# A change to a kernel

A Trainium2 kernel in raw Bass. Each change is traced through the code before it is run; then its result is given, and at the end why.

## The inputs

The reference program's inputs, by name, type and shape:

~~~text
L0_attn_x: float32 [16, 256, 256]
L0_attn_w_q: float32 [256, 256]
L0_attn_b_q: float32 [256]
L0_attn_w_k: float32 [256, 256]
L0_attn_b_k: float32 [256]
L0_attn_w_v: float32 [256, 256]
L0_attn_b_v: float32 [256]
L0_attn_w_g: float32 [256, 256]
L0_attn_b_g: float32 [256]
L0_attn_w_o: float32 [256, 256]
L0_attn_b_o: float32 [256]
L0_attn_gn_weight: float32 [256]
L0_attn_gn_bias: float32 [256]
L0_ffn_router_w: float32 [8, 256]
L0_ffn_gate_up_proj: float32 [8, 256, 1024]
L0_ffn_down_proj: float32 [8, 512, 256]
L0_ffn_shared_gate_w: float32 [256, 512]
L0_ffn_shared_up_w: float32 [256, 512]
L0_ffn_shared_down_w: float32 [512, 256]
~~~

## The kernel

This version passes the check below. Parts that the changes do not touch are left out, as marked.

~~~python
from contextlib import ExitStack
import numpy as np
import concourse.bass as bass
from concourse import mybir
F32 = mybir.dt.float32
F32R = mybir.dt.float32r
I32 = mybir.dt.int32
ALU = mybir.AluOpType
ACT = mybir.ActivationFunctionType
X = mybir.AxisListType.X
P = 128
SEQS, SEQ, D = 16, 256, 256
HEADS = 8
HD = D // HEADS
HALF = HD // 2
PAIRS = SEQS // 2
TOK = 2 * SEQ
TILES = TOK // P
NTILE = SEQS * SEQ // P
KT = D // P
EXPERTS, FF = 8, 512
# ... lines 22 to 27 stand in the diff
SEATS = (EXPERTS - 1) * TOKENS + SLOTS * P
SEAT = 3
EPS = 1e-5
N_IN = 8
ROUTE = 13
PASSES = ((0, 0), (0, 1), (1, 0))
def build(nc, x, w_q, b_q, w_k, b_k, w_v, b_v, w_g, b_g, w_o, b_o, gn_w, gn_b, router_w,
          gate_up, down, sh_gate, sh_up, sh_down, x_t, rotation, squares, token_seats, free_seats, out):
    ctx = ExitStack()
    with ctx:
        def scratch(name, shape, dt=F32):
            return nc.dram_tensor(name, shape, dt, kind="Internal").ap()
        def f32(ap):
# ... lines 41 to 47 stand in the diff
        ident = sb("ident", [P, P])
        causal = sb("causal", [P, P])
        before = sb("before", [P, P])
        ones = sb("ones", [P, P])
        priority = sb("priority", [P, EXPERTS])
        slot_no = sb("slot_no", [P, SLOTS])
# ... lines 54 to 64 left out
        mean_b = sb("mean_b", [P, HEADS])
        wo = sb("wo", [P, KT, D])
# ... lines 67 to 86 stand in the diff
        logits = sb("logits", [P, TILES, EXPERTS])
        top = sb("top", [P, TILES])
# ... lines 89 to 98 left out
        zero = sb("zero", [P, EXPERTS])
        region = sb("region", [P, EXPERTS])
        seat = sb("seat", [P, SLOTS, SEAT], I32)
        places = ExitStack()
        with places:
            p_sb = tensors(places)
            wsgu = p_sb("wsgu", [P, 2, 2, KT, FF], F32R)
            x_res = p_sb("x_res", [P, TILES, D])
            x1T = p_sb("x1T", [P, 2, KT, TOK], F32R)
            x1 = p_sb("x1", [P, TILES, D])
# ... lines 109 to 125 left out
        sb = tensors(ctx)
        w_dn = sb("w_dn", [P, EXPERTS, FT, D])
# ... lines 128 to 138 left out
        sb = tensors(ctx)
# ... lines 140 to 148 left out
            lgT = e_sb("lgT", [EXPERTS, TOK])
        xz = sb("xz", [P, ROWS, 2 * D])
# ... lines 151 to 164 left out
        duo = [ctx.enter_context(nc.psum_tensor(f"duo{i}", [P, 2, 512], F32)) for i in range(4)]
# ... lines 166 to 177 left out
        def new(name):
            return ctx.enter_context(nc.semaphore(name))
        class sig:
# ... lines 181 to 229 left out
            x1_out = new("x1_out")
# ... lines 231 to 233 left out
            gu_ps = new("gu_ps")
# ... lines 235 to 237 left out
            lgT_ok = new("lgT_ok")
            lg_ps = new("lg_ps")
            lg_ok = new("lg_ok")
            dn_ps = new("dn_ps")
            zs_ok = new("zs_ok")
            zs_out = new("zs_out")
            zero_ok = new("zero_ok")
            zrow_out = new("zrow_out")
            free_out = new("free_out")
            route = new("route")
            hot_ok = new("hot_ok")
            rank_ps = new("rank_ps")
            place_ok = new("place_ok")
            pow_ok = new("pow_ok")
            pow1_ok = new("pow1_ok")
            score_ok = new("score_ok")
            ids_ok = new("ids_ok")
            scat = new("scat")
            plan = new("plan")
            plan_ok = new("plan_ok")
            egu_in = [new(f"egu_in{e}") for e in range(EXPERTS)]
            edn_in = new("edn_in")
            ew_hi = new("ew_hi")
            ew_lo = new("ew_lo")
            ew_lo2 = new("ew_lo2")
            xsT_ps = new("xsT_ps")
            xsT_hi = new("xsT_hi")
            xsT_lo = new("xsT_lo")
# ... lines 266 to 274 left out
            lne2_ok = new("lne2_ok")
            lnr2_ok = new("lnr2_ok")
# ... lines 277 to 290 stand in the diff
            return dram.rearrange("(t q p) d -> t p q d", q=q, p=P)[t]
        def seat_wait(eng, s):
            eng.wait_ge(sig.seat_in[s % TURNS], 16 * (s // TURNS + 1))
        def rows_wait(eng, s):
            eng.wait_ge(sig.xz_in[s % ROWS], 16 * (s // ROWS + 1))
        def one(t):
            return slice(t, t + 1) if isinstance(t, int) else bass.ds(t, 1)
        def spread(vector, n=D):
            return bass.AP(vector.tensor, 0, [[0, P], [1, n]])
        def over(ap, n):
            return bass.AP(ap.tensor, ap.offset, [list(ap.ap[0]), [0, n], *[list(a) for a in ap.ap[1:]]])
        def each(ap, n):
            return bass.AP(ap.tensor, ap.offset, [*[list(a) for a in ap.ap], [0, n]])
        block = ctx.enter_context(nc.Block())
        @block.sync
        def _(sp):
# ... lines 307 to 325 left out
            sp.dma_start(x_res[:, :, :], tile_rows(x, 0, TILES)).then_inc(sig.xres_in, 16)
# ... lines 327 to 330 left out
            sp.dma_start(slot_no[:, :], squares[:, 4 * P + EXPERTS:4 * P + EXPERTS + SLOTS]).then_inc(sig.r_in, 16)
# ... lines 332 to 335 left out
            sp.dma_start(seat_d, free_seats).then_inc(sig.free_out, 16)
# ... lines 337 to 341 left out
            def step(t):
                if t and has(t + 1):
                    sp.wait_ge(sig.xT_lo, KT * (t + 1))
                    sp.dma_start(x_in[:, :, :], x_t[t + 1].rearrange("p (k n) -> p k n", k=KT)).then_inc(sig.xin, 16)
                if has(t - 2):
# ... lines 347 to 354 stand in the diff
                    sp.wait_ge(sig.g_ps, KT * PAIRS)
                    gate_up_in(0)
# ... lines 357 to 360 left out
                    gate_up_in(5)
                if t == PAIRS:
# ... lines 363 to 374 stand in the diff
                if s >= TURNS:
                    seat_wait(sp, s - TURNS)
# ... lines 377 to 389 stand in the diff
        def _(act):
            def k_rows(w):
                return w.rearrange("(k p) n -> p k n", p=P)
# ... lines 393 to 437 left out
            def gate_act(t):
                for k in range(KT):
                    act.wait_ge(sig.bias_in, 16 * 2)
                    act.wait_ge(sig.g_ps, KT * t + k + 1)
                    act.wait_ge(sig.yT_ok, at(KT * (t - 1)))
                    nc.scalar.activation(gateT[:, t % 2, k, :], duo[1][:, k, :], ACT.Silu, bias=bias_g[:, k:k + 1])\
                        .then_inc(sig.gate_ok, 1)
            def logits_copy(f):
                act.wait_ge(sig.lgT_ps, f + 1)
                act.wait_ge(sig.lg_ps, f)
                nc.scalar.activation(lgT[:, :], x1_duo(f)[0:EXPERTS, 0, :], ACT.Copy).then_inc(sig.lgT_ok, 1)
            def shared_act(f, j):
                act.wait_ge(sig.gu_ps, 2 * FT * f + 2 * j + 1)
                act.wait_ge(sig.h_ok, at(FT * f + j - 1))
                nc.scalar.activation(s_act[:, j % 2, :], duo[j % 2][:, 0, :], ACT.Silu).then_inc(sig.sact_ok, 1)
            def y_scaled(a):
                for k in range(KT):
# ... lines 455 to 457 left out
                    nc.scalar.activation(yT[:, k, :], duo[3][:, k, :], ACT.Identity, bias=norm_b[:, k:k + 1],
                                         scale=norm_w[:, k:k + 1]).then_inc(sig.yT_n, 1)
# ... lines 460 to 466 stand in the diff
                    nc.scalar.activation(x1_of(f)[:, q, :], x_res[:, q, :], ACT.Identity, bias=nmr[:, q:q + 1],
                                         scale=ln_r[:, q:q + 1]).then_inc(sig.x1_ok, 1)
# ... lines 469 to 487 left out
            for t in range(1, PAIRS + 2):
# ... lines 489 to 522 left out
                if has(f):
# ... lines 524 to 535 left out
                    shared_act(f, 3)
                    if t == PAIRS:
# ... lines 538 to 553 stand in the diff
                    act.wait_ge(sig.eg_ps, at(2 * s))
                    nc.scalar.activation(xsT[:, 0, :, :], duo[3][:, 0, 0:D].rearrange("p (k n) -> p k n", k=KT),
                                         ACT.Copy).then_inc(sig.xsT_hi, 1)
            rows_hi(0)
            for s in range(SLOTS):
# ... lines 559 to 561 left out
                nc.scalar.activation(e_act[:, :], duo[s % 2][:, 0, :], ACT.Silu, scale=f32(seat[:, s, :])[:, 2:3])\
# ... lines 563 to 567 left out
                nc.scalar.activation(ehT[:, :, :], duo[2][:, 0, :].rearrange("p (f n) -> p f n", f=FT), ACT.Copy)\
                    .then_inc(sig.ehT_ok, 1)
        @block.gpsimd
        def _(pool):
            nc.gpsimd.memset(minus_half[:, :], -0.5).then_inc(sig.zero_ok, 1)
            nc.gpsimd.memset(minus_one[:, :], -1.0).then_inc(sig.zero_ok, 1)
            nc.gpsimd.memset(inv_e[:, :], float(np.exp(-1.0))).then_inc(sig.zero_ok, 1)
            nc.gpsimd.memset(y[0:1, 0:2, :], 0.0).then_inc(sig.zero_ok, 1)
# ... lines 576 to 582 stand in the diff
                nc.gpsimd.tensor_tensor(turned[:, g, :, :], turned[:, g, :, :], swapped[:, g, :, :], ALU.add)\
                    .then_inc(sig.turned_ok, 1)
            def group_rstd(a):
                pool.wait_ge(sig.var_ok, 2 * a + 2)
                nc.gpsimd.tensor_scalar(var_e[:, :], var[:, :], EPS, None, ALU.add).then_inc(sig.eps_ok, 1)
# ... lines 588 to 593 left out
            def residual(a):
                pool.wait_ge(sig.c_in, 16 * 4)
                pool.wait_ge(sig.xres_in, 16 * (a + 1))
                nc.gpsimd.tensor_tensor(x_res[:, :, :], x_res[:, :, :], over(bias_o[:, :], TILES),
                                        ALU.add).then_inc(sig.xb_ok, 1)
            def norm_scales(f):
                pool.wait_ge(sig.mv_ok, TILES * (f + 1))
                nc.gpsimd.tensor_scalar(ln_e[:, :], mv[:, :, 1], EPS, None, ALU.add).then_inc(sig.lne_ok, 1)
                nc.gpsimd.tensor_tensor(nm[:, :], mv[:, :, 0], minus_one[:, :], ALU.mult).then_inc(sig.nm_ok, 1)
# ... lines 603 to 608 left out
                nc.gpsimd.tensor_tensor(nmr[:, :], nm[:, :], ln_r[:, :], ALU.mult).then_inc(sig.nmr_ok, 1)
            def expert_rest(e, n):
# ... lines 611 to 617 stand in the diff
                nc.gpsimd.tensor_copy(stage[:, :, 0:2], seats[:, TILES * p:TILES * p + TILES, 0:2])\
                    .then_inc(sig.ids_ok, 1)
                pool.wait_ge(sig.route, ROUTE * p + 2)
                nc.gpsimd.tensor_tensor(powed[:, :], inv_e[:, :], top[:, :], ALU.pow).then_inc(sig.pow_ok, 1)
                pool.wait_ge(sig.pow_ok, p + 1)
                nc.gpsimd.tensor_scalar(powed1[:, :], powed[:, :], 1.0, None, ALU.add).then_inc(sig.pow1_ok, 1)
# ... lines 624 to 635 stand in the diff
                    norm_scales(f)
# ... lines 637 to 639 left out
                if has(a):
                    group_rstd(a)
# ... lines 642 to 660 stand in the diff
                pool.wait_ge(sig.of_ok, s + 1)
                if s:
                    pool.wait_ge(sig.out_done, 16 * s)
                pool.indirect_dma_start(out, bass.IndirectOffsetOnAxis(ap=seat[:, s, 1:2], axis=0),
                                        of[:, s % OUTS, :], None).then_inc(sig.out_done, 16)
            def slot_rstd(s):
                b = slice(s % 2, s % 2 + 1)
                pool.wait_ge(sig.mv2_ok, s + 1)
                nc.gpsimd.tensor_scalar(ln2_e[:, b], mv2[:, s % 2, 1:2], EPS, None, ALU.add).then_inc(sig.lne2_ok, 1)
                pool.wait_ge(sig.lne2_ok, s + 1)
                if s > 1:
# ... lines 672 to 686 stand in the diff
                    gather(s + 3)
                if is_slot(s - 2):
# ... lines 689 to 694 stand in the diff
                for k in range(KT):
                    dve.wait_ge(sig.xT_hi, KT * t + k + 1)
                    nc.vector.tensor_tensor(xT_of(t)[:, 1, k, :], x_in[:, k, :], f32(xT_of(t)[:, 0, k, :]), ALU.subtract)\
                        .then_inc(sig.xT_lo, 1)
            def products(t, s):
# ... lines 700 to 703 left out
                for f, to in enumerate((turned, cross)):
                    last = nc.vector.scalar_tensor_tensor(
# ... lines 706 to 709 left out
                last.then_inc(sig.prod_ok, 1)
            def swap(t, g):
                dve.wait_ge(sig.prod_ok, 4 * t + 2 * g + 2)
                dve.wait_ge(sig.turned_ok, at(2 * (t - 1) + g + 1))
                nc.vector.stream_shuffle(swapped[:, g, :, :], cross[:, g, :, :],
                                         [(i + HALF) % HD for i in range(HD)]).then_inc(sig.swap_ok, 1)
            def masked(a, quad):
                for j in range(2 * quad, 2 * quad + 2):
                    dve.wait_ge(sig.s_off, 8 * a + j + 1)
                    dve.wait_ge(sig.av_ps, at(4 * a + j // 2 - 1))
                    src = sim_duo(a, j)[:, :, :].rearrange("p h (b q) -> p h b q", q=P)[:, :, 0:3:2, :]
                    mask = bass.AP(causal[:, :].tensor, 0, [[P, P], [0, 2], [0, 2], [1, P]])
                    nc.vector.tensor_tensor(sims[:, j % 4, :, 0::2, :], src, mask, ALU.mult).then_inc(sig.s_diag, 1)
            def v_biased(t):
                for i in range(2):
                    dve.wait_ge(sig.v_ps, 2 * t + i + 1)
                    dve.wait_ge(sig.av_ps, 4 * t)
                    nc.vector.tensor_tensor(v[:, 2 * i:2 * i + 2, :], duo[0][:, i, :].rearrange("p (q n) -> p q n", q=2),
                                            over(bias_v[:, :], 2), ALU.add).then_inc(sig.v_ok, 1)
            def x1_lo(f):
                for k in range(KT):
                    dve.wait_ge(sig.x1T_hi, KT * f + k + 1)
                    nc.vector.tensor_tensor(x1T[:, 1, k, :], x1_duo(f)[:, k, :], f32(x1T[:, 0, k, :]), ALU.subtract)\
                        .then_inc(sig.x1T_lo, 1)
            def variance(a):
                for i in range(2):
                    dve.wait_ge(sig.sq_ok, 2 * a + i + 1)
                    dve.wait_ge(sig.eps_ok, a)
                    nc.vector.tensor_reduce(var[:, 16 * i:16 * i + 16],
                                            retT[:, i, :].rearrange("p (h d) -> p h d", d=HD), X, ALU.add)\
# ... lines 740 to 746 stand in the diff
                    nc.vector.tensor_tensor(
                        y[:, 2 * i:2 * i + 2, :].rearrange("p q (h d) -> p (q h) d", d=HD),
                        duo[3][:, i, :].rearrange("p (h d) -> p h d", d=HD),
                        each(rstd[:, 16 * i:16 * i + 16], HD), ALU.mult)\
# ... lines 751 to 757 left out
            def shared_product(f, j):
                dve.wait_ge(sig.gu_ps, 2 * FT * f + 2 * j + 2)
                dve.wait_ge(sig.sact_ok, FT * f + j + 1)
                dve.wait_ge(sig.dn_ps, 2 * f)
                nc.vector.tensor_tensor(hT[:, j, :], duo[j % 2][:, 1, :], s_act[:, j % 2, :], ALU.mult)\
                    .then_inc(sig.h_ok, 1)
            def shared_sum(p, i):
                dve.wait_ge(sig.dn_ps, 2 * p + i + 1)
                dve.wait_ge(sig.x1_ok, TILES * (p + 1))
                dve.wait_ge(sig.zs_out, 16 * p)
# ... lines 768 to 779 left out
            def statistics(p):
                for q in range(TILES):
                    dve.wait_ge(sig.z_ok, 2 * p + q // 2 + 1)
                    nc.vector.bn_stats(stats[:, q, :], x_res[:, q, :]).then_inc(sig.st_ok, 1)
# ... lines 784 to 788 left out
            def expert_lo(e, n):
                dve.wait_ge(sig.ew_hi, n)
                nc.vector.tensor_tensor(w_gu[:, e, :, :].bitcast(F32R), w_gu[:, e, :, :], f32(w_gu_hi[:, e, :, :]),
                                        ALU.subtract).then_inc(sig.ew_lo, 1)
            def later_weights_lo():
                for n, (lo_, raw_, hi_) in enumerate((
                        (wsgu[:, :, 1, :, :], raw_gu[:, :, :, :], wsgu[:, :, 0, :, :]),
# ... lines 796 to 841 stand in the diff
                nc.vector.tensor_copy(logits[:, :, :], x1_duo(p)[:, 1, 0:TILES * EXPERTS].rearrange("p (q e) -> p q e", e=EXPERTS))\
                    .then_inc(sig.route, 1)
                dve.wait_ge(sig.route, at(ROUTE * p + 1))
                dve.wait_ge(sig.pow_ok, at(p))
                nc.vector.tensor_reduce(top[:, :], logits[:, :, :], X, ALU.max).then_inc(sig.route, 1)
                dve.wait_ge(sig.route, at(ROUTE * p + 2))
                nc.vector.tensor_tensor(hot[:, :, :], logits[:, :, :], each(top[:, :], EXPERTS), ALU.is_equal)\
                    .then_inc(sig.route, 1)
                dve.wait_ge(sig.route, at(ROUTE * p + 3))
                nc.vector.tensor_tensor(ranked[:, :, :], hot[:, :, :], over(priority[:, :], TILES), ALU.mult)\
                    .then_inc(sig.route, 1)
                dve.wait_ge(sig.route, at(ROUTE * p + 4))
                nc.vector.tensor_reduce(first_of[:, :], ranked[:, :, :], X, ALU.max).then_inc(sig.route, 1)
                dve.wait_ge(sig.route, at(ROUTE * p + 5))
                nc.vector.tensor_tensor(hot[:, :, :], ranked[:, :, :], each(first_of[:, :], EXPERTS), ALU.is_equal)\
                    .then_inc(sig.hot_ok, 1)
                nc.vector.tensor_copy(start[:, 0, :], start[:, TILES, :]).then_inc(sig.route, 1)
            def find_seats(p):
                dve.wait_ge(sig.rank_ps, at(p + 1))
                totals = x1_duo(p)[:, 1, 2 * TILES * EXPERTS:3 * TILES * EXPERTS].rearrange("p (q e) -> p q e", e=EXPERTS)
                ranks = x1_duo(p)[:, 1, TILES * EXPERTS:2 * TILES * EXPERTS].rearrange("p (q e) -> p q e", e=EXPERTS)
                for q in range(TILES):
                    dve.wait_ge(sig.route, at(ROUTE * p + 6 + q))
                    nc.vector.tensor_tensor(start[:, q + 1, :], start[:, q, :], totals[:, q, :], ALU.add)\
                        .then_inc(sig.route, 1)
                dve.wait_ge(sig.route, at(ROUTE * p + 10))
                nc.vector.tensor_tensor(spot[:, :, :], ranks, start[:, 0:TILES, :], ALU.add).then_inc(sig.route, 1)
                dve.wait_ge(sig.route, at(ROUTE * p + 11))
                dve.wait_ge(sig.hot_ok, at(p + 1))
                nc.vector.tensor_tensor(spot[:, :, :], spot[:, :, :], hot[:, :, :], ALU.mult).then_inc(sig.route, 1)
                dve.wait_ge(sig.route, at(ROUTE * p + 12))
                nc.vector.tensor_reduce(place[:, :], spot[:, :, :], X, ALU.add).then_inc(sig.route, 1)
                dve.wait_ge(sig.route, at(ROUTE * p + 13))
                dve.wait_ge(sig.scat, at(16 * TILES * p))
                nc.vector.tensor_copy(place_i[:, :], place[:, :]).then_inc(sig.place_ok, 1)
# ... lines 877 to 912 left out
            for t in range(1, PAIRS + 2):
# ... lines 914 to 945 left out
                elif t == PAIRS:
                    variance(a)
                    x1_lo(f)
                    expert_lo(0, 3)
                elif has(a):
                    x1_lo(f)
                    variance(a)
# ... lines 953 to 959 stand in the diff
                        choose(f)
                    shared_product(f, 1)
                    group_norm(a)
                    if t == PAIRS:
                        choose(f)
                        gated(a)
                    shared_product(f, 2)
                    find_seats(f)
# ... lines 968 to 976 left out
                    if t == PAIRS:
                        expert_lo(1, 4)
# ... lines 979 to 982 left out
                if has(f):
                    shared_sum(f, 0)
                    if t == PAIRS:
                        x1_lo(a)
# ... lines 987 to 993 stand in the diff
                if is_slot(s):
                    dve.wait_ge(sig.xsT_hi, at(s + 1))
                    nc.vector.tensor_tensor(xsT[:, 1, :, :], duo[3][:, 0, 0:D].rearrange("p (k n) -> p k n", k=KT),
                                            f32(xsT[:, 0, :, :]), ALU.subtract).then_inc(sig.xsT_lo, 1)
            def slot_act(s):
# ... lines 999 to 1002 left out
                nc.vector.scalar_tensor_tensor(out=eh[:, :], in0=duo[s % 2][:, 1, :], scalar=f32(seat[:, s, :])[:, 2:3],
                                               in1=e_act[:, :], op0=ALU.mult, op1=ALU.mult).then_inc(sig.eh_ok, 1)
            def slot_sum(s):
                dve.wait_ge(sig.ed_ps, s + 1)
                rows_wait(dve, s)
# ... lines 1008 to 1015 left out
            def slot_norm(s):
                dve.wait_ge(sig.mv2_ok, s + 1)
                dve.wait_ge(sig.lnr2_ok, s + 1)
                nc.vector.tensor_scalar(of[:, s % OUTS, :], of[:, s % OUTS, :], mv2[:, s % 2, 0:1],
                                        ln2_r[:, s % 2:s % 2 + 1], ALU.subtract, ALU.mult).then_inc(sig.of_ok, 1)
            shared_sum(PAIRS - 1, 1)
            rows_lo(0)
            for s in range(SLOTS + 2):
                if is_slot(s):
                    slot_act(s)
                rows_lo(s + 1)
                if is_slot(s - 2):
# ... lines 1028 to 1033 stand in the diff
            def three(out_, left, right, kt, start=True, stop=True):
                for k in range(kt):
                    for n, (a, b) in enumerate(PASSES):
                        last = mm(out_, left(a, k), right(b, k), start=start and k == 0 and n == 0,
                                  stop=stop and k == kt - 1 and n == len(PASSES) - 1)
                return last
            def project(t, s):
# ... lines 1041 to 1044 left out
                elif s < 2:
                    pe.wait_ge(sig.prod_ok, 4 * (t - 1) + 2)
                    pe.wait_ge(sig.z_ok, at(2 * (t - 2) + s + 1))
# ... lines 1048 to 1051 left out
            def similarities(a, quad):
# ... lines 1053 to 1060 left out
                for kb in range(2):
                    key = SEQ * b + P * kb
                    for i in range(4):
# ... lines 1064 to 1067 left out
                        last = mm(sim_duo(a, j)[:, i % 2, SEQ * kb:SEQ * kb + SEQ - P * kb],
# ... lines 1069 to 1072 left out
            def values(a, n):
# ... lines 1074 to 1081 left out
                for kb in range(2):
                    for i in range(4):
# ... lines 1084 to 1086 left out
                        last = mm(duo[2][HD * i:HD * (i + 1), g, lo:SEQ * (b + 1)],
# ... lines 1088 to 1091 left out
            def v_project(t):
# ... lines 1093 to 1096 left out
                for q in range(TILES):
                    last = three(duo[0][:, q // 2, D * (q % 2):D * (q % 2 + 1)],
# ... lines 1099 to 1108 left out
            def ret_transposes(a):
# ... lines 1110 to 1114 left out
                for g in range(2):
                    for q in range(TILES):
                        last = nc.tensor.transpose(duo[3][:, q // 2, D * (q % 2) + P * g:D * (q % 2) + P * (g + 1)],
                                                   retT[:, g, q * P:(q + 1) * P], ident[:, :])
                last.then_inc(sig.rn_ps, 1)
            def x1_transposes(f):
# ... lines 1121 to 1125 left out
                for k in range(KT):
                    for q in range(TILES):
                        last = nc.tensor.transpose(x1_duo(f)[:, k, q * P:(q + 1) * P],
# ... lines 1129 to 1137 left out
            def gate_up_shared(f, j, i):
                if i == 0:
                    if j < 2:
# ... lines 1141 to 1147 left out
                        else:
                            pe.wait_ge(sig.h_ok, FT * f)
                    else:
                        pe.wait_ge(sig.h_ok, FT * f + j - 1)
                three(duo[j % 2][:, i, :], lambda part, k: wsgu[:, i, part, k, j * P:(j + 1) * P],
                      lambda part, k: x1T[:, part, k, :], KT).then_inc(sig.gu_ps, 1)
            def logits_transposes(f):
                pe.wait_ge(sig.lgT_ok, f + 1)
                for q in range(TILES):
                    last = nc.tensor.transpose(x1_duo(f)[:, 1, q * EXPERTS:(q + 1) * EXPERTS],
                                               lgT[:, q * P:(q + 1) * P], ident[0:EXPERTS, 0:EXPERTS])
                last.then_inc(sig.lg_ps, 1)
            def rank(f):
                pe.wait_ge(sig.hot_ok, f + 1)
                w = TILES * EXPERTS
                flat = hot[:, :, :].rearrange("p t e -> p (t e)")
                mm(x1_duo(f)[:, 1, w:2 * w], before[:, :], flat, start=True, stop=True)
                mm(x1_duo(f)[:, 1, 2 * w:3 * w], ones[:, :], flat, start=True, stop=True).then_inc(sig.rank_ps, 1)
            def y_transposes(a):
                pe.wait_ge(sig.rn_ok, 2 * (a + 1))
                for k in range(KT):
# ... lines 1169 to 1174 stand in the diff
                        last = mm(duo[2][:, q // 2, D * (q % 2):D * (q % 2 + 1)], hT[:, n, q * P:(q + 1) * P],
                                  wsd[:, n, :], start=(n == 0), stop=(n == FT - 1))
                    return last
                if half == 0:
                    if f == PAIRS - 1:
                        pe.wait_ge(sig.zs_ok, 2 * f)
                    else:
                        pe.wait_ge(sig.route, ROUTE * f + 11)
                    pe.wait_ge(sig.h_ok, FT * (f + 1) - 1)
                    down_part(0, range(FT - 1))
                    down_part(2, range(FT - 1))
                    pe.wait_ge(sig.h_ok, FT * (f + 1))
                    down_part(0, [FT - 1])
# ... lines 1188 to 1193 stand in the diff
                pe.wait_ge(sig.yT_ok, KT * (a + 1))
                for q in range(TILES):
                    for k in range(KT):
                        last = mm(duo[3][:, q // 2, D * (q % 2):D * (q % 2 + 1)], yT[:, k, q * P:(q + 1) * P],
                                  wo[:, k, :], start=(k == 0), stop=(k == KT - 1))
                    if q % 2:
                        last.then_inc(sig.o_ps, 1)
# ... lines 1201 to 1204 left out
            for t in range(1, PAIRS + 2):
# ... lines 1206 to 1230 left out
                if has(f):
# ... lines 1232 to 1234 left out
                        logits_transposes(f)
                    gate_up_shared(f, 0, 1)
# ... lines 1237 to 1244 stand in the diff
                    gate_up_shared(f, 2, 0)
                    gate_up_shared(f, 2, 1)
                    if t <= PAIRS:
                        rank(f)
# ... lines 1249 to 1254 left out
                if has(f):
                    shared_down(f, 0)
                    if t == PAIRS:
                        x1_transposes(a)
# ... lines 1259 to 1278 stand in the diff
                if s > 1:
                    pe.wait_ge(sig.eh_ok, s - 1)
                e = expert_of(s)
                for half in range(2):
                    three(duo[s % 2][:, half, :], lambda part, k: xsT[:, part, k, :],
                          lambda part, k: gu_flat[part][:, bass.ds(e * (KT * 2 * FF) + (k * 2 + half) * FF, FF)],
                          KT).then_inc(sig.eg_ps, 1)
            def slot_down(s):
# ... lines 1287 to 1289 left out
                else:
                    pe.wait_ge(sig.edn_in, 16 * EXPERTS)
                e = expert_of(s)
                for f in range(FT):
                    last = mm(duo[2][:, 1, 0:D], ehT[:, f, :], dn_flat[:, bass.ds(e * (FT * D) + f * D, D)],
                              start=(f == 0), stop=(f == FT - 1))
                last.then_inc(sig.ed_ps, 1)
            def slot_hidden(s):
                pe.wait_ge(sig.eh_ok, s + 1)
                if s:
                    pe.wait_ge(sig.ehT_ok, s)
# ... lines 1301 to 1310 stand in the diff
                slot_transposes(s + 1)
                if is_slot(s - 1):
# ... lines 1313 to 1318 stand in the diff
    xs_ = np.linspace(start, stop, HALF, dtype=f)
    theta = (f(1.0) / np.power(f(10000.0), xs_)).astype(f)
# ... lines 1321 to 1377 left out
~~~

## The check

Each version is built for the chip and then run in the instruction-level simulator with its race detector on. The run must end, and the outputs must be finite and agree with the reference within bounds. A version can fail by a data race, a semaphore race, a deadlock, NaN or inf, wrong values, a read of memory that it has not written, or a refusal by the build. The simulator fills memory that was never written with NaN and refuses most reads of bytes that still belong to an earlier tile. The race detector takes semaphore waits and drains, with what follows from them, as order. Queue order serves between TensorE's matmuls and transposes, except in the row-tile case below; on another engine it does not order a compute instruction's write after an earlier compute instruction's read, whatever the distance. It also counts as data races, when nothing orders them, two engines on one PSUM bank and 32-partition quadrant, reads included; two matmuls from different row tiles of one tiling mode into one bank and quadrant; and two Pool instructions in which different Q7 cores both read or both write the same 16 partitions, the cores being counted from each operand's start partition. A wait on an engine's compute instruction covers its earlier compute instructions. Most reads of SBUF or PSUM bytes last written under another tensor's name are refused, padding included.

## Change 1, to the kernel above

~~~diff
--- before.py
+++ after.py
@@ -22,6 +22,7 @@
 FT = FF // P
 SLOTS = NTILE + EXPERTS - 1
 TOKENS = SEQS * SEQ
+EARLY = NTILE - TILES - (EXPERTS - 1)
 ROWS = 5
 OUTS = 4
 TURNS = 8
@@ -41,7 +42,6 @@
             return ap.bitcast(F32)
         def tensors(stack):
             return lambda name, shape, dt=F32: stack.enter_context(nc.sbuf_tensor(name, shape, dt))
-        x1_d = scratch("x1_d", [TOKENS + 1, D])
         xz_d = scratch("xz_d", [TOKENS + 1, 2 * D])
         seat_d = scratch("seat_d", [SEATS, SEAT], I32)
         sb = tensors(ctx)
@@ -67,20 +67,23 @@
         wsd = sb("wsd", [P, FT, D])
         with ExitStack() as gates:
             gateT = tensors(gates)("gateT", [P, 2, KT, TOK])
+        x1_last = sb("x1_last", [P, TILES, D])
         count = sb("count", [P, EXPERTS])
         count_up = sb("count_up", [P, EXPERTS], I32)
         slots_i = sb("slots_i", [P, EXPERTS], I32)
         slots_f = sb("slots_f", [P, EXPERTS])
         slot_end = sb("slot_end", [P, EXPERTS])
         skip = sb("skip", [P, EXPERTS])
-        passed = sb("passed", [P, SLOTS, EXPERTS - 1])
-        skipped = sb("skipped", [P, SLOTS, EXPERTS - 1])
+        early_end = sb("early_end", [P, EXPERTS])
+        early_n = sb("early_n", [P, EXPERTS])
+        passed = sb("passed", [P, EARLY, EXPERTS - 1])
+        skipped = sb("skipped", [P, EARLY, EXPERTS - 1])
         slot_e = sb("slot_e", [P, SLOTS])
         slot_ei = sb("slot_ei", [P, SLOTS], I32)
         slot_r = sb("slot_r", [P, SLOTS])
         slot_row = sb("slot_row", [P, SLOTS])
         slot_ri = sb("slot_ri", [P, SLOTS], I32)
-        rest = sb("rest", [P, 4 * TOK - 2 * SLOTS * (EXPERTS - 1) - 5 * SLOTS - 6 * EXPERTS])
+        rest = sb("rest", [P, 2 * TOK - 2 * EARLY * (EXPERTS - 1) - 5 * SLOTS - 8 * EXPERTS])
         seats = sb("seats", [P, NTILE, SEAT], I32)
         stage = sb("stage", [P, TILES, SEAT], I32)
         place_i = sb("place_i", [P, TILES], I32)
@@ -277,14 +280,13 @@
             of_ok = new("of_ok")
             seat_in = [new(f"seat_in{i}") for i in range(TURNS)]
             xz_in = [new(f"xz_in{i}") for i in range(ROWS)]
-            x_only_in = [new(f"x_only_in{i}") for i in range(2)]
             out_done = new("out_done")
         def at(value):
             return max(value, 0)
         def has(i):
             return 0 <= i < PAIRS
         def x1_of(p):
-            return x_res if p == PAIRS - 1 else x1
+            return x1_last if p == PAIRS - 1 else x1
         def is_slot(s):
             return 0 <= s < SLOTS
         def tile_rows(dram, t, q):
@@ -347,8 +349,6 @@
                     sp.wait_ge(sig.x1_ok, TILES * (t - 1))
                     if has(t - 1):
                         sp.dma_start(x_res[:, :, :], tile_rows(x, t - 1, TILES)).then_inc(sig.xres_in, 16)
-                    sp.dma_start(tile_rows(x1_d[0:TOKENS, :], t - 2, TILES), x1_of(t - 2)[:, :, :])\
-                        .then_inc(sig.x1_out, 16)
                     sp.dma_start(tile_rows(xz_d[0:TOKENS, 0:D], t - 2, TILES), x1_of(t - 2)[:, :, :])\
                         .then_inc(sig.x1_out, 16)
                 if t == PAIRS - 1:
@@ -363,12 +363,17 @@
                     sp.wait_ge(sig.s_ps, 8 * PAIRS)
                     gate_up_in(2)
                 if t == PAIRS + 1:
+                    down_in(4)
                     sums_out(t - 3)
+                    sp.wait_ge(sig.x1_out, 16 * PAIRS)
+                    down_in(7)
                 if has(t - 2) and t < PAIRS:
                     sums_out(t - 2)
             def sums_out(p):
                 sp.wait_ge(sig.zs_ok, 2 * (p + 1))
                 sp.dma_start(tile_rows(xz_d[0:TOKENS, D:2 * D], p, TILES), zs[:, :, :]).then_inc(sig.zs_out, 16)
+            def down_in(e):
+                sp.dma_start(w_dn[:, e, :, :], down[e].rearrange("(k p) n -> p k n", p=P)).then_inc(sig.edn_in, 16)
             for t in range(PAIRS + 2):
                 step(t)
             def seat_load(s):
@@ -377,13 +382,18 @@
                 row = sp.value_load(slot_ri[0:1, one(s)], min_val=0, max_val=SEATS - P)
                 sp.dma_start(seat[:, s, :], seat_d[bass.ds(row, P), :]).then_inc(sig.seat_in[s % TURNS], 16)
             sp.wait_ge(sig.plan_ok, 2)
+            sp.wait_ge(sig.scat, 16 * (NTILE - TILES))
+            for s in range(5):
+                seat_load(s)
+            sp.wait_ge(sig.gu_ps, 2 * FT * PAIRS)
+            down_in(5)
+            down_in(6)
+            sums_out(PAIRS - 1)
+            for s in range(5, EARLY):
+                seat_load(s)
+            sp.wait_ge(sig.plan_ok, 4)
             sp.wait_ge(sig.scat, 16 * NTILE)
-            for s in range(4):
-                seat_load(s)
-            sums_out(PAIRS - 1)
-            sp.wait_ge(sig.x1_out, 32 * PAIRS)
-            sp.dma_start(w_dn[:, 4, :, :], down[4].rearrange("(k p) n -> p k n", p=P)).then_inc(sig.edn_in, 16)
-            for s in range(4, SLOTS):
+            for s in range(EARLY, SLOTS):
                 seat_load(s)
             sp.wait_ge(sig.out_done, 16 * SLOTS)
         @block.scalar
@@ -460,7 +470,7 @@
             def first_norm(f):
                 act.wait_ge(sig.nmr_ok, f + 1)
                 if x1_of(f) is x1:
-                    act.wait_ge(sig.x1_out, 32 * f)
+                    act.wait_ge(sig.x1_out, 16 * f)
                     act.wait_ge(sig.x1T_ps, f)
                     act.wait_ge(sig.zs_ok, 2 * f)
                 for q in range(TILES):
@@ -538,16 +548,9 @@
                         expert_hi(4)
                 if has(a) and t < PAIRS:
                     y_scaled(a)
-            def down_in(first_, after):
-                for e in range(first_, after):
-                    act.dma_start(w_dn[:, e, :, :], down[e].rearrange("(k p) n -> p k n", p=P))\
-                        .then_inc(sig.edn_in, 16)
             act.wait_ge(sig.gu_ps, 2 * FT * PAIRS)
-            down_in(0, 4)
-            down_in(5, 7)
-            act.wait_ge(sig.x1_out, 32 * (PAIRS - 1))
-            act.wait_ge(sig.zs_ok, 2 * (PAIRS - 1))
-            down_in(7, 8)
+            for e in range(4):
+                act.dma_start(w_dn[:, e, :, :], down[e].rearrange("(k p) n -> p k n", p=P)).then_inc(sig.edn_in, 16)
             def rows_hi(s):
                 if is_slot(s):
                     act.wait_ge(sig.xsT_ps, at(s + 1))
@@ -576,7 +579,6 @@
             pool.wait_ge(sig.zero_ok, 4)
             pool.dma_start(xz_d[TOKENS:TOKENS + 1, :], y[0:1, 0:2, :].rearrange("p q d -> p (q d)"))\
                 .then_inc(sig.zrow_out, 16)
-            pool.dma_start(x1_d[TOKENS:TOKENS + 1, :], y[0:1, 0, :]).then_inc(sig.zrow_out, 16)
             def turn(t, g):
                 pool.wait_ge(sig.swap_ok, 2 * t + g + 1)
                 pool.wait_ge(sig.prod_ok, 4 * t + 2 * g + 2)
@@ -611,7 +613,7 @@
                 pool.wait_ge(sig.ew_hi, n)
                 nc.gpsimd.tensor_tensor(w_gu[:, e, :, :].bitcast(F32R), w_gu[:, e, :, :], f32(w_gu_hi[:, e, :, :]),
                                         ALU.subtract).then_inc(sig.ew_lo2, 1)
-            def take_seats(p):
+            def seat_scores(p):
                 pool.wait_ge(sig.scat, 16 * TILES * p)
                 pool.wait_ge(sig.free_out, 16)
                 pool.wait_ge(sig.r_in, 16 * N_IN)
@@ -624,12 +626,17 @@
                 pool.wait_ge(sig.pow1_ok, p + 1)
                 nc.gpsimd.tensor_tensor(f32(stage[:, :, :])[:, :, 2], powed1[:, :], minus_one[:, :], ALU.pow)\
                     .then_inc(sig.score_ok, 1)
-                pool.wait_ge(sig.ids_ok, p + 1)
-                pool.wait_ge(sig.score_ok, p + 1)
-                pool.wait_ge(sig.place_ok, p + 1)
+            def seat_scatter(p, q):
+                if q == 0:
+                    pool.wait_ge(sig.ids_ok, p + 1)
+                    pool.wait_ge(sig.score_ok, p + 1)
+                    pool.wait_ge(sig.place_ok, p + 1)
+                pool.indirect_dma_start(seat_d, bass.IndirectOffsetOnAxis(ap=place_i[:, q:q + 1], axis=0),
+                                        stage[:, q, :], None).then_inc(sig.scat, 16)
+            def take_seats(p):
+                seat_scores(p)
                 for q in range(TILES):
-                    pool.indirect_dma_start(seat_d, bass.IndirectOffsetOnAxis(ap=place_i[:, q:q + 1], axis=0),
-                                            stage[:, q, :], None).then_inc(sig.scat, 16)
+                    seat_scatter(p, q)
             for t in range(PAIRS + 2):
                 a, f = t - 1, t - 2
                 if has(f) and t <= PAIRS:
@@ -642,19 +649,23 @@
                     residual(a)
                 if t == PAIRS:
                     norm_scales(a)
-                if has(f):
+                if has(f) and t <= PAIRS:
                     take_seats(f)
-                if t == PAIRS:
-                    expert_rest(4, 7)
+            pool.wait_ge(sig.plan_ok, 2)
             expert_rest(5, EXPERTS)
-            pool.wait_ge(sig.zrow_out, 32)
-            pool.wait_ge(sig.plan_ok, 2)
-            pool.wait_ge(sig.x1_out, 32 * PAIRS)
+            pool.wait_ge(sig.zrow_out, 16)
+            pool.wait_ge(sig.x1_out, 16 * PAIRS)
+            pool.wait_ge(sig.zs_out, 16 * (PAIRS - 1))
             def gather(s):
                 if s >= ROWS:
                     pool.wait_ge(sig.sum_ok, s - ROWS + 1)
+                if s == ROWS - 1:
+                    pool.wait_ge(sig.lg_ps, PAIRS)
+                if s == EARLY:
+                    pool.wait_ge(sig.zs_out, 16 * PAIRS)
                 seat_wait(pool, s)
-                pool.indirect_dma_start(xz[:, s % ROWS, :], None, xz_d,
+                known = xz_d[0:TOKENS - TOK, :] if s < EARLY else xz_d
+                pool.indirect_dma_start(xz[:, s % ROWS, :], None, known,
                                         bass.IndirectOffsetOnAxis(ap=seat[:, s, 0:1], axis=0))\
                     .then_inc(sig.xz_in[s % ROWS], 16)
             def scatter(s):
@@ -672,15 +683,8 @@
                     pool.wait_ge(sig.of_ok, s - 1)
                 nc.gpsimd.tensor_tensor(ln2_r[:, b], ln2_e[:, b], minus_half[:, 0:1], ALU.pow)\
                     .then_inc(sig.lnr2_ok, 1)
-            for s in range(2):
-                seat_wait(pool, s)
-                pool.indirect_dma_start(xz[:, s, 0:D], None, x1_d,
-                                        bass.IndirectOffsetOnAxis(ap=seat[:, s, 0:1], axis=0))\
-                    .then_inc(sig.x_only_in[s], 16)
-            pool.wait_ge(sig.zs_out, 16 * PAIRS)
-            for s in range(2):
-                pool.wait_ge(sig.xsT_ps, s + 1)
-                gather(s)
+            gather(0)
+            gather(1)
             gather(2)
             for s in range(SLOTS + 2):
                 if is_slot(s + 3):
@@ -689,6 +693,13 @@
                     scatter(s - 2)
                 if is_slot(s - 1):
                     slot_rstd(s - 1)
+                if s == 4:
+                    seat_scores(PAIRS - 1)
+                if s == 7:
+                    for i in range(TURNS):
+                        pool.wait_ge(sig.seat_in[i], 16 * len(range(i, EARLY, TURNS)))
+                if 0 <= s - 7 < TILES:
+                    seat_scatter(PAIRS - 1, s - 7)
         @block.vector
         def _(dve):
             def x_lo(t):
@@ -740,7 +751,7 @@
                         .then_inc(sig.var_ok, 1)
             def group_norm(a):
                 if a == 0:
-                    dve.wait_ge(sig.zrow_out, 32)
+                    dve.wait_ge(sig.zrow_out, 16)
                 for i in range(2):
                     dve.wait_ge(sig.rstd_ok, 2 * a + i + 1)
                     dve.wait_ge(sig.yT_ps, a)
@@ -796,46 +807,83 @@
                         (wr[:, 1, :, :], raw_r[:, :, :], wr[:, 0, :, :]))):
                     dve.wait_ge(sig.w_hi, n + 5)
                     nc.vector.tensor_tensor(lo_, raw_, f32(hi_), ALU.subtract).then_inc(sig.w_lo, 1)
-            def last_routing(f):
-                choose(f)
+            def last_products(f):
                 shared_product(f, 0)
-                find_seats(f)
-                plan_slots()
-                for j in range(1, FT):
+                expert_lo(2, 5)
+                shared_product(f, 1)
+                expert_lo(3, 6)
+                for j in range(2, FT):
                     shared_product(f, j)
-                    if j == 2:
-                        expert_lo(3, 6)
-            def plan_slots():
-                dve.wait_ge(sig.route, ROUTE * PAIRS)
+                expert_lo(4, 7)
+            def counted(first_, add):
                 nc.vector.tensor_tensor(count[:, :], start[:, TILES, :], region[:, :], ALU.subtract).then_inc(sig.plan, 1)
-                nc.vector.memset(zero[:, :], 0.0).then_inc(sig.plan, 1)
-                dve.wait_ge(sig.plan, 2)
-                nc.vector.tensor_scalar(count_up[:, :], count[:, :], float(P - 1), None, ALU.add).then_inc(sig.plan, 1)
-                dve.wait_ge(sig.plan, 3)
+                dve.wait_ge(sig.plan, first_ + 1)
+                nc.vector.tensor_scalar(count_up[:, :], count[:, :], float(add), None, ALU.add).then_inc(sig.plan, 1)
+                dve.wait_ge(sig.plan, first_ + 2)
                 nc.vector.tensor_scalar(slots_i[:, :], count_up[:, :], 7, None, ALU.logical_shift_right)\
                     .then_inc(sig.plan, 1)
-                dve.wait_ge(sig.plan, 4)
+                dve.wait_ge(sig.plan, first_ + 3)
                 nc.vector.tensor_copy(slots_f[:, :], slots_i[:, :]).then_inc(sig.plan, 1)
-                dve.wait_ge(sig.plan, 5)
-                nc.vector.tensor_tensor_scan(slot_end[:, :], slots_f[:, :], zero[:, :], 0.0, ALU.add, ALU.add)\
+                dve.wait_ge(sig.plan, first_ + 4)
+            def plan_early():
+                dve.wait_ge(sig.route, ROUTE * (PAIRS - 1))
+                nc.vector.memset(zero[:, :], 0.0).then_inc(sig.plan, 1)
+                counted(1, 0)
+                nc.vector.tensor_tensor_scan(early_end[:, :], slots_f[:, :], zero[:, :], 0.0, ALU.add, ALU.add)\
                     .then_inc(sig.plan, 1)
                 nc.vector.tensor_scalar(skip[:, :], slots_f[:, :], -float(P), float(TOKENS), ALU.mult, ALU.add)\
                     .then_inc(sig.plan, 1)
                 dve.wait_ge(sig.plan, 7)
-                nc.vector.tensor_tensor(passed[:, :, :], each(slot_no[:, :], EXPERTS - 1),
-                                        over(slot_end[:, 0:EXPERTS - 1], SLOTS), ALU.is_ge).then_inc(sig.plan, 1)
+                nc.vector.tensor_tensor(passed[:, :, :], each(slot_no[:, 0:EARLY], EXPERTS - 1),
+                                        over(early_end[:, 0:EXPERTS - 1], EARLY), ALU.is_ge).then_inc(sig.plan, 1)
                 dve.wait_ge(sig.plan, 8)
-                nc.vector.tensor_reduce(slot_e[:, :], passed[:, :, :], X, ALU.add).then_inc(sig.plan, 1)
-                nc.vector.tensor_tensor(skipped[:, :, :], passed[:, :, :], over(skip[:, 0:EXPERTS - 1], SLOTS), ALU.mult)\
+                nc.vector.tensor_tensor(skipped[:, :, :], passed[:, :, :], over(skip[:, 0:EXPERTS - 1], EARLY), ALU.mult)\
                     .then_inc(sig.plan, 1)
-                dve.wait_ge(sig.plan, 10)
-                nc.vector.tensor_copy(slot_ei[:, :], slot_e[:, :]).then_inc(sig.plan_ok, 1)
-                nc.vector.tensor_reduce(slot_r[:, :], skipped[:, :, :], X, ALU.add).then_inc(sig.plan, 1)
+                nc.vector.tensor_reduce(slot_e[:, 0:EARLY], passed[:, :, :], X, ALU.add).then_inc(sig.plan, 1)
+                dve.wait_ge(sig.plan, 9)
+                nc.vector.tensor_reduce(slot_r[:, 0:EARLY], skipped[:, :, :], X, ALU.add).then_inc(sig.plan, 1)
                 dve.wait_ge(sig.plan, 11)
-                nc.vector.scalar_tensor_tensor(out=slot_row[:, :], in0=slot_no[:, :], scalar=float(P), in1=slot_r[:, :],
-                                               op0=ALU.mult, op1=ALU.add).then_inc(sig.plan, 1)
+                nc.vector.scalar_tensor_tensor(out=slot_row[:, 0:EARLY], in0=slot_no[:, 0:EARLY], scalar=float(P),
+                                               in1=slot_r[:, 0:EARLY], op0=ALU.mult, op1=ALU.add).then_inc(sig.plan, 1)
+                nc.vector.tensor_copy(slot_ei[:, 0:EARLY], slot_e[:, 0:EARLY]).then_inc(sig.plan_ok, 1)
                 dve.wait_ge(sig.plan, 12)
-                nc.vector.tensor_copy(slot_ri[:, :], slot_row[:, :]).then_inc(sig.plan_ok, 1)
+                nc.vector.tensor_copy(slot_ri[:, 0:EARLY], slot_row[:, 0:EARLY]).then_inc(sig.plan_ok, 1)
+            def plan_counts():
+                dve.wait_ge(sig.route, ROUTE * PAIRS)
+                counted(12, P - 1)
+                nc.vector.tensor_scalar(early_end[:, :], early_end[:, :], float(EARLY), None, ALU.min).then_inc(sig.plan, 1)
+                dve.wait_ge(sig.plan, 17)
+                nc.vector.tensor_copy(early_n[:, 0:1], early_end[:, 0:1]).then_inc(sig.plan, 1)
+                nc.vector.tensor_tensor(early_n[:, 1:EXPERTS], early_end[:, 1:EXPERTS], early_end[:, 0:EXPERTS - 1],
+                                        ALU.subtract).then_inc(sig.plan, 1)
+                dve.wait_ge(sig.plan, 19)
+                nc.vector.tensor_tensor(count[:, :], slots_f[:, :], early_n[:, :], ALU.subtract).then_inc(sig.plan, 1)
+                nc.vector.tensor_tensor(skip[:, 0:EXPERTS - 1], early_n[:, 1:EXPERTS], slots_f[:, 0:EXPERTS - 1],
+                                        ALU.subtract).then_inc(sig.plan, 1)
+                dve.wait_ge(sig.plan, 21)
+                nc.vector.tensor_tensor_scan(slot_end[:, :], count[:, :], zero[:, :], 0.0, ALU.add, ALU.add)\
+                    .then_inc(sig.plan, 1)
+            def plan_late():
+                late = SLOTS - EARLY
+                dve.wait_ge(sig.plan, 22)
+                nc.vector.tensor_tensor(passed[:, 0:late, :], each(slot_no[:, 0:late], EXPERTS - 1),
+                                        over(slot_end[:, 0:EXPERTS - 1], late), ALU.is_ge).then_inc(sig.plan, 1)
+                nc.vector.tensor_scalar(skip[:, 0:EXPERTS - 1], skip[:, 0:EXPERTS - 1], float(P), float(TOKENS),
+                                        ALU.mult, ALU.add).then_inc(sig.plan, 1)
+                dve.wait_ge(sig.plan, 24)
+                nc.vector.tensor_tensor(skipped[:, 0:late, :], passed[:, 0:late, :], over(skip[:, 0:EXPERTS - 1], late),
+                                        ALU.mult).then_inc(sig.plan, 1)
+                nc.vector.tensor_reduce(slot_e[:, EARLY:SLOTS], passed[:, 0:late, :], X, ALU.add).then_inc(sig.plan, 1)
+                nc.vector.tensor_scalar(slot_row[:, EARLY:SLOTS], slot_no[:, 0:late], early_n[:, 0:1], float(P),
+                                        ALU.add, ALU.mult).then_inc(sig.plan, 1)
+                dve.wait_ge(sig.plan, 25)
+                nc.vector.tensor_reduce(slot_r[:, EARLY:SLOTS], skipped[:, 0:late, :], X, ALU.add).then_inc(sig.plan, 1)
+                dve.wait_ge(sig.plan, 28)
+                nc.vector.tensor_copy(slot_ei[:, EARLY:SLOTS], slot_e[:, EARLY:SLOTS]).then_inc(sig.plan_ok, 1)
+                nc.vector.tensor_tensor(slot_row[:, EARLY:SLOTS], slot_row[:, EARLY:SLOTS], slot_r[:, EARLY:SLOTS], ALU.add)\
+                    .then_inc(sig.plan, 1)
+                dve.wait_ge(sig.plan, 29)
+                nc.vector.tensor_copy(slot_ri[:, EARLY:SLOTS], slot_row[:, EARLY:SLOTS]).then_inc(sig.plan_ok, 1)
             def choose(p):
                 dve.wait_ge(sig.lg_ps, p + 1)
                 dve.wait_ge(sig.r_in, 16 * N_IN)
@@ -953,7 +1001,7 @@
                 if has(t + 1):
                     x_lo(t + 1)
                 if t == PAIRS + 1:
-                    last_routing(f)
+                    last_products(f)
                 elif has(f):
                     shared_product(f, 0)
                     if t < PAIRS:
@@ -987,7 +1035,7 @@
                     if t <= PAIRS:
                         shared_sum(f, 1)
                     if t == PAIRS:
-                        expert_lo(2, 5)
+                        plan_early()
                 if has(a) and t < PAIRS:
                     output_sum(a)
             def rows_lo(s):
@@ -1028,6 +1076,14 @@
                     slot_norm(s - 2)
                 if is_slot(s - 1):
                     slot_sum(s - 1)
+                if s == 2:
+                    choose(PAIRS - 1)
+                if s == 4:
+                    find_seats(PAIRS - 1)
+                if s == 6:
+                    plan_counts()
+                if s == 7:
+                    plan_late()
         @block.tensor
         def _(pe):
             mm = nc.tensor.matmul
@@ -1169,6 +1225,15 @@
                     for q in range(TILES):
                         last = nc.tensor.transpose(duo[3][:, k, q * P:(q + 1) * P], y[:, q, k * P:(k + 1) * P], ident[:, :])
                 last.then_inc(sig.yT_ps, 1)
+            def slot_transposes(s):
+                if is_slot(s):
+                    if s == 0:
+                        pe.wait_ge(sig.lgT_ok, PAIRS)
+                    rows_wait(pe, s)
+                    pe.wait_ge(sig.xsT_lo, at(s))
+                    for k in range(KT):
+                        last = nc.tensor.transpose(duo[3][:, 0, k * P:(k + 1) * P], xz[:, s % ROWS, k * P:(k + 1) * P], ident[:, :])
+                    last.then_inc(sig.xsT_ps, 1)
             def shared_down(f, half):
                 def down_part(q, parts):
                     for n in parts:
@@ -1188,6 +1253,8 @@
                     down_part(1, range(FT)).then_inc(sig.dn_ps, 1)
                 else:
                     down_part(2, [FT - 1])
+                    if f == PAIRS - 1:
+                        slot_transposes(0)
                     down_part(3, range(FT)).then_inc(sig.dn_ps, 1)
             def output(a):
                 pe.wait_ge(sig.c_in, 16 * 4)
@@ -1237,8 +1304,6 @@
                     if t <= PAIRS:
                         logits_transposes(f)
                     gate_up_shared(f, 1, 0)
-                    if t == PAIRS + 1:
-                        rank(f)
                     gate_up_shared(f, 1, 1)
                     if t == PAIRS:
                         y_transposes(a)
@@ -1259,20 +1324,11 @@
                     shared_down(f, 1)
                 if has(a) and t < PAIRS:
                     output(a)
-            def slot_transposes(s):
-                if is_slot(s):
-                    if s < 2:
-                        pe.wait_ge(sig.x_only_in[s], 16)
-                    else:
-                        rows_wait(pe, s)
-                    pe.wait_ge(sig.xsT_lo, at(s))
-                    for k in range(KT):
-                        last = nc.tensor.transpose(duo[3][:, 0, k * P:(k + 1) * P], xz[:, s % ROWS, k * P:(k + 1) * P], ident[:, :])
-                    last.then_inc(sig.xsT_ps, 1)
             gu_flat = (w_gu_hi[:, :, :, :].rearrange("p e k n -> p (e k n)"),
                        w_gu[:, :, :, :].rearrange("p e k n -> p (e k n)").bitcast(F32R))
             dn_flat = w_dn[:, :, :, :].rearrange("p e f n -> p (e f n)")
             def expert_of(s):
+                pe.wait_ge(sig.plan_ok, 2 if s < EARLY else 4)
                 return pe.value_load(slot_ei[0:1, one(s)], min_val=0, max_val=EXPERTS - 1)
             def slot_gate_up(s):
                 pe.wait_ge(sig.xsT_lo, s + 1)
@@ -1301,10 +1357,8 @@
                 for f in range(FT):
                     last = nc.tensor.transpose(duo[2][:, 0, f * P:(f + 1) * P], eh[:, f * P:(f + 1) * P], ident[:, :])
                 last.then_inc(sig.ehT_ps, 1)
-            pe.wait_ge(sig.plan_ok, 2)
-            slot_transposes(0)
-            pe.wait_ge(sig.ew_lo, EXPERTS - 2)
-            pe.wait_ge(sig.ew_lo2, 2)
+            pe.wait_ge(sig.ew_lo, EXPERTS - 1)
+            pe.wait_ge(sig.ew_lo2, 1)
             for s in range(SLOTS + 1):
                 if is_slot(s):
                     slot_gate_up(s)
@@ -1313,6 +1367,8 @@
                     slot_down(s - 1)
                 if is_slot(s):
                     slot_hidden(s)
+                if s == 3:
+                    rank(PAIRS - 1)
 def tables():
     f = np.float32
     start, stop = f(0.0), f(1.0)
~~~

### Trace

1. The hunks in order.
- Constants: `EARLY` = 32-4-7 = 21. `x1_d` goes.
- SBUF over gateT's bytes: `x1_last`, `early_end`, `early_n`, smaller `passed`/`skipped`, `rest` resized.
- `x_only_in` goes; `x1_of(7)` becomes `x1_last`.
- SP: one x1 store per pair; `down_in(4)` and `down_in(7)` at t=9; five seat loads, then `down_in(5)`, `down_in(6)`, `sums_out(7)`, loads 5..20, and 21..38 after `plan_ok` 4.
- ACT: `x1_out` 16*f; only w_dn 0..3 loaded.
- Pool: `take_seats` split; gathers start early; last scores at s=4, last scatters at s=7..10.
- DVE: `last_products`, `plan_early`, `plan_counts`, `plan_late`; `choose(7)` at s=2, `find_seats(7)` at s=4.
- PE: `slot_transposes(0)` inside `shared_down(7, 1)`, `rank(7)` at s=3, `plan_ok` waits in `expert_of`.

2. Space. gateT is 2*2*512 = 2048 floats. The new set is 1024 + 8*8 + 2*21*7 + 5*39 = 1577, and `rest` is 1024-294-195-64 = 471, total 2048. The total in floats is unchanged.

3. Does `x1_last` overwrite live gates? It covers gateT's first 1024 floats, the `t % 2 == 0` half, last used by pair 6. `first_norm(7)` waits `nmr_ok` 8, which follows `mv_ok` 32 from DVE statistics of pair 7, later on DVE than the gating of pair 6. The plan tensors cover the odd half, read by `gated(7)` at t=8. `plan_early` waits `route` 91, whose last increments come from `find_seats(6)`, issued after `gated(7)`; a wait on an engine's compute instruction covers its earlier compute instructions. Both halves are ordered.

4. w_dn against the `places` tensors: wsgu 16 KiB is experts 0..3, x_res 4 KiB is 4, x1T 8 KiB is 5 and 6, x1 is 7.
- `down_in(4)` at t=9 follows `sp.wait_ge(sig.x1_ok, 32)`: the last normalisation has read x_res, and pair 7's residual rows now live in `x1_last`.
- `down_in(7)` follows `zs_ok` 14 (inside `sums_out(6)`) and `x1_out` 128, so pair 6's sum and store are over.
- `down_in(5)` and `down_in(6)` follow `gu_ps` 64, after every shared gate-up read of x1T.
- Four ACT and four SP loads give the 128 on `edn_in`.

5. x1_out counts. Each pair now adds 16. `first_norm(f)` for f<7 waits 16*f, and store f needs `x1_ok` from that norm, so stores 0..6 are serial. Stores 6 and 7 may overlap, but the later waits ask for all 128, so the Trainium skill's warning on two DMAs sharing a semaphore does not bite.

6. `plan_early` counts: memset 1, count 2, count_up 3, slots_i 4, slots_f 5, scan 6, skip 7, passed 8, skipped 9, slot_e 10, slot_r 11, slot_row 12; the waits 2,3,4,5,7,8,9,11,12 match. Is 21 safe? After 3584 tokens, the remainders sum to a multiple of 128 no greater than 8*127 = 1016, so at most 896; full tiles number at least (3584-896)/128 = 21. Every early slot is full and its ids stay below 3584, within `xz_d[0:TOKENS - TOK, :]`.

7. `plan_counts`: `counted(12, 127)` gives 13..16, min 17, early_n 18 and 19, count 20, skip 21, scan 22. `plan_late`: 23, 24, skipped 25, slot_e 26, slot_row 27, slot_r 28, sum 29; waits 22,24,25,28,29 fit. Row of late slot i in expert e: 128*(i + early_n[0] + Σ(early_n[j+1]-slots[j])) + 4096e, which equals 128*(i - end[e-1] + early_n[e]) + 4096e. The largest is 7*4096 + 38*128, exactly `SEATS - P`. `passed[:, 0:late]` needs 18 of 21 rows. Old reads of skip, passed and early_end are covered by earlier `plan` waits on the same engine. The [P,1] scalar `early_n[:, 0:1]` was waited for at 19, avoiding the stale same-engine scalar read the Trainium skill describes.

8. seat_d. Early loads wait `scat` 448. Could pair 7's scatters hit rows being loaded? At s=7 Pool waits every `seat_in[i]` to its early count (48 for i=0..4, 32 for 5..7) before `seat_scatter(7, 0)`. Late loads wait `scat` 512, so they cannot supply those increments. Closed both ways.

9. xz_d. Pool waits `x1_out` 128 and `zs_out` 112 before gather 0. `sums_out(7)` writes rows 3584 and up, outside `known`; from s=21 the gather waits `zs_out` 128, and the zero row has `zrow_out` 16.

10. Does the PE/Pool/SP ring deadlock? `shared_down(7, 1)` now waits for gather 0: that needs seat 0 (SP, before its `gu_ps` wait), `plan_ok` 2 (DVE, end of t=8), and `ew_hi` 8 through `expert_rest(5, EXPERTS)`. The ACT line for the eighth high part is left out. None of the printed predecessors depends on `dn_ps` 16. SP's `sums_out(7)` waits `zs_ok` 16, while seats 0..4 are already loaded, enough for gathers 0..4.

11. Slot loop. `rank(7)` on PE at s=3 needs `choose(7)` at DVE s=2, which needs `ed_ps` 2 from PE s=2: fine. DVE s=4 `find_seats` needs that rank, already issued. Pool s=4 needs `route` 93 from DVE s=2; Pool s=7 needs `place_ok` 8 from DVE s=4. Gather 21 at Pool s=18 needs `plan_ok` 4 (DVE s=7) and `scat` 512 (Pool s=10). All go forward.

12. PSUM. The condition `if f == PAIRS - 1: pe.wait_ge(sig.zs_ok, 2 * f)`, beside the route wait for other pairs, indicates that pair 7's x1_duo is not duo[2]; the old rank between gate-ups excludes duo[0] and duo[1]. That leaves duo[3]: logits and ranks in bank 1, slot transposes in bank 0. Before transpose 0, `lgT_ok` 8 ends ACT's read of bank 0. DVE's late reads of bank 1 are ordered with rank by `hot_ok` and `rank_ps`.

13. Overlays of xz. Row 4 matches lgT's 2 KiB, and `if s == ROWS - 1: pool.wait_ge(sig.lg_ps, PAIRS)` protects it. What stood under rows 0..3 is left out, as is what xsT, now written while `down_part(3)` may still run, might overlay. Printed lines show no conflict.

14. Expert halves: experts 4 and 2 go to DVE in `last_products`, Pool keeps 5; the PE waits move from 6 and 2 to 7 and 1, so the total of 8 is kept.

15. Weighing. No printed line yields a fault. The riskiest new accesses are the late scatter into seat_d, closed by the s=7 `seat_in` waits, and the early gather, closed by `zs_out` and `x1_out`. Residual doubt lies in the left-out overlays under xz and xsT. The forecast is a pass.

Verdict before the run: it passes the check (chance of passing: 77 in 100).

### Result

The version passed the check. It also gave the right result on a Trainium2 chip.

## Why change 1 passed

A near version failed with a data race:

~~~text
RaceCondition: Single-core race (core 0)
WRITE(xz) without proper synchronization with prior op READ(lgT) which is PE instruction #1793, but this WRITE is only synchronized with PE instructions through #1786. The current op is SDMA packets on SWDGE queue 0 (qPoolDynamic) engines 0,1,2,3,4,5,6,7,8,9,10,11,12,13,14,15 (#33 on engine 0).
Prior Instruction I-7059 :  PE Matmult wait:S[lgT_ok]>=8 out=[dt.float32@duo3_set+512:[[1024, 128], [1, 8]]] in=[dt.float32@ident_set:[[128, 8], [1, 8]], dt.float32@lgT_set:[[512, 8], [1, 128]]] start_tensor_calc=True stop_tensor_calc=True is_transpose=True tile_size=(32, 128) tile_position=(0, 0) 
[cut]
~~~

From that version to this one:

~~~diff
--- before.py
+++ after.py
@@ -389,4 +389,5 @@
             down_in(5)
             down_in(6)
+            sums_out(PAIRS - 1)
             for s in range(5, EARLY):
                 seat_load(s)
@@ -395,7 +396,4 @@
             for s in range(EARLY, SLOTS):
                 seat_load(s)
-            for r in range(ROWS):
-                sp.wait_ge(sig.xz_in[r], 16 * len(range(r, EARLY, ROWS)))
-            sums_out(PAIRS - 1)
             sp.wait_ge(sig.out_done, 16 * SLOTS)
         @block.scalar
@@ -662,8 +660,11 @@
                 if s >= ROWS:
                     pool.wait_ge(sig.sum_ok, s - ROWS + 1)
+                if s == ROWS - 1:
+                    pool.wait_ge(sig.lg_ps, PAIRS)
                 if s == EARLY:
                     pool.wait_ge(sig.zs_out, 16 * PAIRS)
                 seat_wait(pool, s)
-                pool.indirect_dma_start(xz[:, s % ROWS, :], None, xz_d,
+                known = xz_d[0:TOKENS - TOK, :] if s < EARLY else xz_d
+                pool.indirect_dma_start(xz[:, s % ROWS, :], None, known,
                                         bass.IndirectOffsetOnAxis(ap=seat[:, s, 0:1], axis=0))\
                     .then_inc(sig.xz_in[s % ROWS], 16)
~~~

The change brings the slot gathers ahead of pair 7's routing. The most exposed place is an overlay: a gather into `xz` can land on `lgT` while PE still transposes pair 7's logits. In `gather`, `if s == ROWS - 1: pool.wait_ge(sig.lg_ps, PAIRS)` closes it. `lg_ps` reaches 8 on the last of pair 7's four transposes, and by the stated check a wait on it covers that engine's earlier compute instructions.

The near version lacks that line. Its message names a SWDGE `WRITE(xz)` against PE #1793, `READ(lgT)`, waiting `lgT_ok` for 8, so a pair-7 logits transpose; the write was ordered only through #1786. It does not print the `xz` row. Row 4 is likely: the guard stands at s = 4, and one row and `lgT` are both 2 KiB per partition. Gather 4 precedes `slot_rstd(0)` on Pool, so no slot result orders it.

In the kernel before the change, `plan_ok` 2 came after `choose` of pair 7, which waits `lg_ps` 8, and `gather` also followed `zs_out` 128. Now `plan_ok` 2 comes from `plan_early`. The deciding rule, that unordered accesses to the same bytes, at least one of them a write, are a race, comes from the stated check and the message. The near version on a chip: not run.

The trace in hindsight. The forecast was right. Step 13 decided it: it paired `lgT` with an `xz` row and quoted the `lg_ps` wait. Step 15 ranked the `seat_d` scatter and the `zs_out`/`x1_out` gather waits as riskiest; the near version failed on the step 13 overlay.

Step 14 is false in "experts 4 and 2 go to DVE": `expert_lo(2, 5)` was already on DVE and only moved into `last_products`; expert 4 alone left Pool, which is why the waits change by one, 6 and 2 to 7 and 1.

Step 13 rested on left-out placement; the message confirms that `xz` overlaps `lgT`. Step 12 inferred duo[3]; the message's output `duo3_set+512` confirms bank 1. The pass closes, for the simulator, the remaining overlay doubts of steps 13 and 15.

To carry over. When a change issues a DMA into an overlaid buffer earlier, list what the old, later wait implied for every tensor sharing those bytes, and check that a remaining wait still covers that tensor's last reader.
